# A change to a kernel

A Trainium2 kernel in Tile. Each change is traced through the code before it is run; then its result is given, and at the end why.

## The inputs

From the reference program:

~~~python
kernel_name = 'mk_sandwich_d1_jaxref_r4_4ada02'
~~~

The reference program's inputs, by name, type and shape:

~~~text
L0_attn_x: float32 [2, 2048, 256]
L0_attn_g: float32 [1]
L0_attn_uv_w: float32 [1152, 256]
L0_attn_gamma: float32 [2, 128]
L0_attn_beta: float32 [2, 128]
L0_attn_w_rel: float32 [511]
L0_attn_o_w: float32 [256, 512]
L0_attn_res_scale: float32 [256]
L0_ffn_gate_weight: float32 [32, 256]
L0_ffn_e_score_correction_bias: float32 [32]
L0_ffn_experts_gate_up: float32 [32, 256, 256]
L0_ffn_experts_down: float32 [32, 256, 128]
L0_ffn_shared_gate_w: float32 [256, 256]
L0_ffn_shared_up_w: float32 [256, 256]
L0_ffn_shared_down_w: float32 [256, 256]
~~~

## The kernel

This version passes the check below. Parts that the changes do not touch are left out, as marked.

~~~python
import math
from contextlib import ExitStack
import concourse.bass as bass
import concourse.tile as tile
from concourse import mybir
from concourse.bass import ts, ds
from concourse.masks import make_identity
from concourse._compat import with_exitstack
F32 = mybir.dt.float32
F32R = mybir.dt.float32r
BF16 = mybir.dt.bfloat16
I32 = mybir.dt.int32
AF = mybir.ActivationFunctionType
ALU = mybir.AluOpType
AX = mybir.AxisListType
PSUM = bass.MemoryType.PSUM
DRAM = bass.MemoryType.DRAM
P = 128
B, L, D = 2, 2048, 256
S = 128
E = 2 * D
NT = B * L
BLK = 512
TB = BLK // P
NB = L // BLK
NJ = L // P
NBLK = NT // BLK
DC = D // P
EC = E // P
NEXP, INNER, TOPK = 32, 128, 6
SI = 2 * INNER
# ... lines 32 to 35 left out
TOEP_LEFT = 384
TOEP_I0 = L - BLK
TOEP_COLS = TOEP_LEFT + BLK
TOEP_LEN = TOEP_COLS + P - 1
SENTINEL = -1.0e38
TAKEN = -2.0e38
REGION = NT
CAP = 768
HALF = CAP // 2
HT = HALF // P
EARLY = HALF
OV = 28
OV_LIST = 2 * P
OV_TILES = (REGION - CAP) // P
OV_MAX = 160
# ... lines 51 to 58 stand in the diff
        mybir.DependencyInfo(mybir.DependencyClass.Sync, mybir.DependencyReason.DATA),
        reason=why,
    )
def in_order(tc, later, earlier):
    tc.add_manual_dep(
        later.ins, earlier.ins.name,
        mybir.DependencyInfo(mybir.DependencyClass.NoSync, mybir.DependencyReason.DATA),
        reason="the later one waits for longer",
    )
@with_exitstack
def sandwich_kernel(ctx: ExitStack, tc: tile.TileContext, a):
    nc = tc.nc
    isq = 1.0 / math.sqrt(S)
# ... lines 72 to 80 stand in the diff
    x1_d = [dram.tile([P, TB, D], F32, name=f"x1_d{i}") for i in range(NBLK)]
    xs = dram.tile([NEXP * REGION, ROW], F32, name="xs")
    planes = [dram.tile([NT + CAP, D], F32, name=f"plane{i}") for i in range(2)]
    ov_d = dram.tile([OV_LIST, 4], F32, name="ov_d")
    def x_rows(blk):
        return a["x"][ts(blk, BLK), :].rearrange("(c p) d -> p c d", p=P)
    tctx = ExitStack()
    tok = tctx.enter_context(tc.tile_pool(name="tok", bufs=1, side="right"))
    actx = ExitStack()
    att = actx.enter_context(tc.tile_pool(name="att", bufs=1))
    pctx = ExitStack()
    proj = pctx.enter_context(tc.tile_pool(name="proj", bufs=1, side="right"))
    def x4(name):
        return tok.tile([P, TB, D], F32, tag="x4", bufs=3, name=name)
# ... lines 95 to 100 left out
    def f512(name):
        return proj.tile([P, BLK], F32, tag="f", bufs=7, name=name)
    def split(hi, lo, src, on_act=True):
        if on_act:
            nc.scalar.activation(hi, src, AF.Copy)
        else:
            nc.vector.tensor_copy(hi, src)
        nc.vector.tensor_tensor(lo, src, hi.bitcast(F32), ALU.subtract)
    def load_uv(lo, n, dc):
        raw = f512("w_uv_raw")
        nc.scalar.dma_start(out=raw[:, :n], in_=uv_w[:, dc, lo : lo + n])
        split(w_uv_h[:, dc, lo : lo + n], w_uv_l[:, dc, lo : lo + n], raw[:, :n])
    ident = const.tile([P, P], F32, name="ident")
    make_identity(nc, ident)
    gb_sb = const.tile([P, 8], F32, name="gb_sb")
    nc.sync.dma_start(out=gb_sb, in_=a["gb"])
    g_sb = const.tile([P, 1], F32, name="g_sb")
    nc.sync.dma_start(out=g_sb, in_=a["g"].partition_broadcast(P))
    for dc in range(DC):
        load_uv(2 * E, S, dc)
    for lo in (E, 0):
        for dc in range(DC):
            load_uv(lo, E, dc)
    half_neg = const.tile([P, TB], F32, name="half_neg")
    nc.gpsimd.memset(half_neg, -0.5)
    w_last = const.tile([P, 1], F32, name="w_last")
    nc.sync.dma_start(
        out=w_last, in_=a["w_pad"][TOEP_LEN - 1 : TOEP_LEN].partition_broadcast(P)
    )
    wb = const.tile([P, 1], F32, name="wb")
    nc.vector.tensor_scalar(wb, w_last, isq, None, ALU.mult)
# ... lines 132 to 140 stand in the diff
    base_bc = const.tile([P, NEXP], F32, name="base_bc")
    tokbase = const.tile([P, TB], F32, name="tokbase")
    stage = const.tile([P, TB, ROW], F32, name="stage")
    grp = const.tile([P, TB, NGROUP + 8 - TOPG], F32, name="grp")
    cand = const.tile([P, TB, NEXP + 8 - TOPK], F32, name="cand")
    mask16 = const.tile([P, TB + 1, NEXP], BF16, name="mask16")
    before = const.tile([P, TB + 1, NEXP], BF16, name="before")
    mean1, r1 = {}, {}
    pads = []
    def later_loads():
# ... lines 151 to 154 left out
        for i in range(2):
            raw = f512("w_o_raw").rearrange("p (c n) -> p c n", c=2)
            nc.sync.dma_start(out=raw, in_=o_w[:, ts(i, 2), :])
            split(w_o_h[:, ts(i, 2), :], w_o_l[:, ts(i, 2), :], raw)
        rev = x4("toep_rev").rearrange("p c d -> p (c d)")[:, :TOEP_COLS]
        w_pad = a["w_pad"]
        nc.sync.dma_start(
            out=rev, in_=bass.AP(w_pad.tensor, w_pad.offset, [[1, P], [1, TOEP_COLS]])
        )
        nc.vector.tensor_copy(toep, rev[:, ::-1])
        raw = f512("tri_raw")[:, :P]
        nc.sync.dma_start(out=raw, in_=a["tri"])
        nc.vector.tensor_copy(tri, raw)
# ... lines 168 to 176 left out
        flat = x4("pads").rearrange("p c d -> p (c d)")[:, : HT * ROW]
        pads.append(stage[:, 0:HT, :])
        pads.append(flat.rearrange("p (j r) -> p j r", j=HT))
        nc.vector.memset(pads[1], 0.0)
        for h in range(CAP // HALF):
            nc.sync.dma_start(out=pads[h][:, :, C_TOK : C_TOK + 1], in_=a["dump"][h])
    def init_region(e):
        for h in range(CAP // HALF):
            lo = e * REGION + h * HALF
            nc.sync.dma_start(
                out=xs[lo : lo + HALF, :].rearrange("(p j) r -> p j r", p=P),
                in_=pads[h],
            )
    def init_plane(i, k):
        n = (NT + CAP) // P
        lo, hi = k * n // 4, (k + 1) * n // 4
        nc.sync.dma_start(
            out=planes[i].rearrange("(p c) d -> p c d", p=P)[:, lo:hi, :],
            in_=stage[:, TB - 1 : TB, 0:D].to_broadcast([P, hi - lo, D]),
# ... lines 196 to 203 left out
    def rsqrt(x, tag, pool=small):
# ... lines 205 to 209 left out
        nc.vector.scalar_tensor_tensor(t, x, -0.5, y, ALU.mult, ALU.mult)
        nc.vector.tensor_tensor(t, t, y, ALU.mult)
        r = pool.tile([P, TB], F32, tag=tag, name=f"r_{tag}")
        nc.vector.scalar_tensor_tensor(r, t, 1.5, y, ALU.add, ALU.mult)
        return r
    def rstd(var, tag, pool=small):
        ve = small.tile([P, TB], F32, tag="ve", name=f"ve_{tag}")
        nc.vector.tensor_scalar(ve, var, EPS, None, ALU.add)
        return rsqrt(ve, tag, pool)
    def center_scale(dst, src, mean, r):
        for c in range(TB):
            ins = nc.vector.tensor_scalar(
                dst[:, c, 0:D], src[:, c, :], mean[:, c : c + 1], r[:, c : c + 1],
                ALU.subtract, ALU.mult,
            )
        return ins
    def mm3(out, l, r, first, last):
        lh, ll = l
        rh, rl = r
        nc.tensor.matmul(out, lh, rh, start=first, stop=False)
        nc.tensor.matmul(out, lh, rl, start=False, stop=False)
        nc.tensor.matmul(out, ll, rh, start=False, stop=last)
    kT, vv = {}, {}
    q_first = {}
    def project(b, ib, x_t=None):
        blk = b * NB + ib
        s = {}
        def load():
            if x_t is None:
                s["x"] = x4(f"x_p{blk}")
                nc.sync.dma_start(out=s["x"], in_=x_rows(blk))
            else:
                s["x"] = x_t
            s["ct"] = f512(f"cos{blk}")
            nc.sync.dma_start(out=s["ct"], in_=a["cosT"][:, ts(ib, BLK)])
            s["st"] = f512(f"sin{blk}")
            nc.sync.dma_start(out=s["st"], in_=a["sinT"][:, ts(ib, BLK)])
        def norm():
            xn = s["x"]
            mean, _ = stats(xn, "mv1")
# ... lines 250 to 272 left out
        def transposes():
            s["xh"] = proj.tile([P, DC, BLK], F32R, tag="xTh", name=f"xTh{blk}")
            s["xl"] = proj.tile([P, DC, BLK], F32R, tag="xTl", name=f"xTl{blk}")
            for dc in range(DC):
                pt = bank("M", 2, "pt")
# ... lines 278 to 280 left out
        def x_of(dc, sl=slice(None)):
# ... lines 282 to 319 left out
        def v_part(c):
            if c == 0:
                vv[ib] = (
                    att.tile([P, TB, E], F32R, tag=f"vh{ib}", name=f"vh{blk}"),
                    att.tile([P, TB, E], F32R, tag=f"vl{ib}", name=f"vl{blk}"),
# ... lines 325 to 331 left out
        def u_part(ec):
            pu = bank("M", 2, "pu")
# ... lines 334 to 350 left out
    scatters = []
    def after(blk, gated):
        s = {}
        def load():
            s["x"] = x4(f"x_t{blk}")
            nc.sync.dma_start(out=s["x"], in_=x_rows(blk))
# ... lines 357 to 369 left out
        def out_project(cc):
            po = bank("M", 2, "po").rearrange("p (c d) -> p c d", c=2)
# ... lines 372 to 387 left out
        def ffn_input():
# ... lines 389 to 391 left out
            ins = nc.vector.tensor_scalar(
# ... lines 393 to 395 left out
        def transposes():
            s["hT"] = s["a"].rearrange("p a b -> p (a b)").rearrange("p (c n) -> p c n", c=DC)
            for dc in range(DC):
                pt = bank("M", 2, "pth")
# ... lines 400 to 406 left out
        def gate():
            pl = bank("M", 2, "pl")[:, : TB * NEXP].rearrange("p (c e) -> p c e", c=TB)
# ... lines 409 to 416 left out
        def route():
            score = s["score"]
            bc = lambda t, shape: t.to_broadcast(shape)
# ... lines 420 to 479 left out
        def ranks():
# ... lines 481 to 492 left out
            nc.vector.tensor_tensor(
                v, pr[:, 0:n].rearrange("p (c e) -> p c e", c=TB),
                carry[:, None, :].to_broadcast([P, TB, NEXP]), ALU.add,
            )
            nc.vector.tensor_tensor(v, v, s["mask"], ALU.mult)
            nc.vector.tensor_tensor(carry, carry, pr[:, n : n + NEXP], ALU.add)
            slot = tok.tile([P, TB, 8], F32, tag="slot", name="slot")
            for t in range(TB):
                nc.vector.max(out=slot[:, t, :], in_=v[:, t, :])
            s["idx"] = idx = tok.tile([P, TB, 8], I32, tag="idx", bufs=2, name=f"idx{blk}")
            nc.vector.tensor_scalar(idx, slot, 1.0, None, ALU.subtract)
        def dispatch(c):
            for k in range(TOPK):
                ins = nc.gpsimd.indirect_dma_start(
                    out=xs,
                    out_offset=bass.IndirectOffsetOnAxis(ap=s["idx"][:, c, k : k + 1], axis=0),
                    in_=stage[:, c, :], in_offset=None,
                )
                if scatters:
                    tc.declare_no_dep(
                        ins.ins, group="dispatch", reason="each row is written once"
                    )
                tc.add_to_no_dep_group("dispatch", ins.ins)
                scatters.append(ins)
        return [
            load, res, lambda: out_project(0), lambda: out_project(1), x1, ffn_input,
            transposes, gate, route, ranks,
        ] + [(lambda c=c: dispatch(c)) for c in range(TB)]
    def weights_of(ib, q, jt):
        pq = bank("Q", 2, "pq")
        kh, kl = kT[jt // TB]
        sl = ts(jt % TB, P)
        mm3(pq, (kh[:, sl], kl[:, sl]), q, True, True)
        r = att.tile([P, BLK], F32, tag="r", bufs=3, name="r")
        at = ib * BLK - jt * P - TOEP_I0 + TOEP_LEFT
        if at >= 0:
            nc.vector.tensor_tensor(r, pq, toep[:, at : at + BLK], ALU.add)
            nc.scalar.activation(r, r, AF.Relu, scale=isq)
        else:
            nc.scalar.activation(r, pq, AF.Relu, bias=wb, scale=isq)
        nc.scalar.activation(r, r, AF.Square)
        h = att.tile([P, BLK], F32R, tag="rh", bufs=4, name="rh")
        l = att.tile([P, BLK], F32R, tag="rl", bufs=4, name="rl")
        split(h, l, r, on_act=False)
        return h, l
    AHEAD = 3
    for step in project(0, 0, x_first):
        step()
# ... lines 541 to 546 left out
    for blk in range(NBLK):
# ... lines 548 to 550 left out
        u = tok.tile([P, EC, BLK], F32, tag="u", name=f"u{blk}")
        nc.sync.dma_start(out=u, in_=u_d[blk])
        av = [bank("A", 4, f"av{blk}_{ec}") for ec in range(EC)]
        for jt in range(NJ):
# ... lines 555 to 560 left out
            while len(ahead) < min(AHEAD, NJ - jt):
                ahead.append(weights_of(ib, q, jt + len(ahead)))
            kr = ahead.pop(0)
            vh, vl = vv[jt // TB]
            for ec in range(EC):
                mm3(
                    av[ec],
                    (vh[:, jt % TB, ts(ec, P)], vl[:, jt % TB, ts(ec, P)]), kr,
                    jt == 0, jt == NJ - 1,
                )
            if jt == NJ - 4 and blk + 1 < NBLK:
                q_next = q_load(blk + 1) if (blk + 1) % NB else None
            for _ in range(3):
                if inits:
                    inits.pop(0)()
            end = max([t for t, _ in side], default=now)
            share = -(-len(side) // max(1, end - now + 1)) if side else 0
            must = max([0] + [
                -(-sum(1 for t, _ in side if t <= d) // max(1, d - now + 1))
                for d in {t for t, _ in side}
            ])
            for _ in range(min(len(side), max(share, must))):
                side.pop(0)[1]()
            now += 1
        gated = []
        for ec in range(EC):
            nc.vector.tensor_tensor(u[:, ec, :], av[ec], u[:, ec, :], ALU.mult)
        for ec in range(EC):
            h = tok.tile([P, BLK], F32R, tag="gh", bufs=EC, name=f"gh{blk}_{ec}")
            l = tok.tile([P, BLK], F32R, tag="gl", bufs=EC, name=f"gl{blk}_{ec}")
            split(h, l, u[:, ec, :])
            gated.append((h, l))
        side += [(now + 9, f) for f in after(blk, gated)]
        if blk + 1 < NBLK:
            q = q_next if (blk + 1) % NB else None
        if blk == NB:
# ... lines 597 to 602 stand in the diff
    nc = tc.nc
    bank, split, mm3, small, const = v["bank"], v["split"], v["mm3"], v["small"], v["const"]
    xs, planes, ov_d = v["xs"], v["planes"], v["ov_d"]
    hT_d, x1_d, carry, base_bc = v["hT_d"], v["x1_d"], v["carry"], v["base_bc"]
    ident, scatters, last_steps = v["ident"], v["scatters"], v["last_steps"]
    stats, rstd, center_scale = v["stats"], v["rstd"], v["center_scale"]
    wp = ctx.enter_context(tc.tile_pool(name="wp", bufs=2, reuse_waits="tile"))
    mo = ctx.enter_context(tc.tile_pool(name="mo", bufs=2, reuse_waits="tile"))
# ... lines 611 to 629 stand in the diff
    def w_dn(w):
        return w[0][:, DC, :], w[1][:, DC, :]
    last_group = [[], []]
    group_key = [None, None]
    this_group = [[], []]
    def scatter_add(pl, key, y, idx):
        ins = nc.gpsimd.indirect_dma_start(
            out=planes[pl], out_offset=bass.IndirectOffsetOnAxis(ap=idx, axis=0),
            in_=y, in_offset=None, compute_op=ALU.add,
        )
        if key != group_key[pl]:
            last_group[pl], this_group[pl], group_key[pl] = this_group[pl], [], key
        elif this_group[pl]:
            tc.declare_no_dep(
                ins.ins, group=f"{pl}_{key}", reason="an expert has each token once"
            )
        tc.add_to_no_dep_group(f"{pl}_{key}", ins.ins)
# ... lines 647 to 709 stand in the diff
        n = mo.tile([P, NEXP], F32, tag="l_n", bufs=1, name="l_n")
        nc.vector.tensor_tensor(n, carry, base_bc, ALU.subtract)
        thr = mo.tile([P, T], F32, tag="l_thr", bufs=1, name="l_thr")
        nc.sync.dma_start(out=thr, in_=a["ov_thr"].partition_broadcast(P))
        cmp = mo.tile([P, NEXP, T], F32, tag="l_cmp", bufs=1, name="l_cmp")
        nc.vector.tensor_tensor(
            cmp, n[:, :, None].to_broadcast([P, NEXP, T]),
            thr[:, None, :].to_broadcast([P, NEXP, T]), ALU.is_gt,
        )
        cnt = mo.tile([P, NEXP], F32, tag="l_cnt", bufs=1, name="l_cnt")
        nc.vector.tensor_reduce(cnt, cmp, AX.X, ALU.add)
        inc = [cnt]
        k = 1
        while k < NEXP:
            t = mo.tile([P, NEXP], F32, tag=f"l_inc{k}", bufs=1, name=f"l_inc{k}")
            nc.vector.tensor_copy(t[:, 0:k], inc[-1][:, 0:k])
            nc.vector.tensor_tensor(
                t[:, k:NEXP], inc[-1][:, k:NEXP], inc[-1][:, 0 : NEXP - k], ALU.add
            )
            inc.append(t)
            k *= 2
        upto = inc[-1]
        start = mo.tile([P, NEXP], F32, tag="l_start", bufs=1, name="l_start")
        nc.vector.tensor_tensor(start, upto, cnt, ALU.subtract)
        pos = mo.tile([P, 2], F32, tag="l_pos", bufs=1, name="l_pos")
        nc.sync.dma_start(out=pos, in_=a["ov_pos"])
        eid = mo.tile([P, NEXP], F32, tag="l_eid", bufs=1, name="l_eid")
        nc.sync.dma_start(out=eid, in_=a["ov_eid"].partition_broadcast(P))
        out = mo.tile([P, 2, 4], F32, tag="l_out", bufs=1, name="l_out")
        for c in range(2):
            p_c = pos[:, c : c + 1]
            one = mo.tile([P, NEXP], F32, tag="l_one", name="l_one")
            nc.vector.tensor_scalar(one, start, p_c, None, ALU.is_le)
            two = mo.tile([P, NEXP], F32, tag="l_two", name="l_two")
            nc.vector.tensor_scalar(two, upto, p_c, None, ALU.is_gt)
            nc.vector.tensor_tensor(one, one, two, ALU.mult)
            f = mo.tile([P, 4], F32, tag="l_f", name="l_f")
            for i, src in enumerate((eid, start, n)):
                nc.vector.tensor_tensor(two, one, src, ALU.mult)
                nc.vector.tensor_reduce(f[:, i : i + 1], two, AX.X, ALU.add)
            nc.vector.tensor_reduce(f[:, 3:4], one, AX.X, ALU.add)
            at = mo.tile([P, 3], F32, tag="l_at", name="l_at")
            nc.vector.tensor_tensor(at[:, 0:1], p_c, f[:, 1:2], ALU.subtract)
            nc.vector.tensor_scalar(
                at[:, 0:1], at[:, 0:1], float(P), float(CAP), ALU.mult, ALU.add
            )
            nc.vector.tensor_scalar(at[:, 1:2], f[:, 2:3], float(P), None, ALU.subtract)
            nc.vector.tensor_tensor(at[:, 1:2], at[:, 0:1], at[:, 1:2], ALU.min)
            nc.vector.tensor_tensor(at[:, 2:3], at[:, 0:1], at[:, 1:2], ALU.subtract)
            nc.vector.tensor_scalar(at[:, 2:3], at[:, 2:3], float(P), None, ALU.subtract)
            nc.vector.tensor_tensor(at[:, 1:3], at[:, 1:3], f[:, 3:4].to_broadcast([P, 2]), ALU.mult)
            nc.vector.tensor_copy(out[:, c, 0:1], f[:, 0:1])
            nc.vector.tensor_scalar(
                out[:, c, 1:2], f[:, 0:1], float(REGION), None, ALU.mult
            )
            nc.vector.tensor_tensor(out[:, c, 1:2], out[:, c, 1:2], at[:, 1:2], ALU.add)
            nc.vector.tensor_scalar(out[:, c, 2:3], at[:, 2:3], float(P), None, ALU.add)
            nc.vector.tensor_copy(out[:, c, 3:4], f[:, 3:4])
        nc.sync.dma_start(out=ov_d.rearrange("(c p) k -> p c k", p=P), in_=out)
        total = mo.tile([1, 1], I32, tag="l_total", bufs=1, name="l_total")
        nc.vector.tensor_copy(total, upto[0:1, NEXP - 1 : NEXP])
        lists["eid"], lists["total"] = eid, total
        lists["lane"] = pos[:, 0:1]
        bc = mo.tile([P, OV, 4], F32, tag="l_bc", bufs=1, name="l_bc")
        nc.sync.dma_start(
            out=bc, in_=ov_d[0:OV, :].rearrange("s k -> (s k)").partition_broadcast(P)
        )
# ... lines 777 to 855 stand in the diff
            skip_runtime_bounds_check_because="no input gives more of them",
        )
        with tc.If(total > OV):
            with tc.For_i(OV, total, 1) as i:
                entry = mo.tile([P, 4], F32, tag="entry", bufs=1, name="entry")
                nc.sync.dma_start(
                    out=entry,
                    in_=ov_d[ds(i, 1), :].rearrange("s k -> (s k)").partition_broadcast(P),
# ... lines 864 to 872 stand in the diff
        sh["gl"] = sh["pool"].tile([P, DC, 2 * SI], F32R, tag="sgl", bufs=1, name="sgl")
        sh["dh"] = sh["pool"].tile([P, 2, D], F32R, tag="sdh", bufs=1, name="sdh")
        sh["dl"] = sh["pool"].tile([P, 2, D], F32R, tag="sdl", bufs=1, name="sdl")
        for i, n in enumerate(("s_gateT", "s_upT", "s_dnT")):
            raw = wp.tile([P, 3, D], F32, tag="raw", name=f"sraw{i}")
            nc.sync.dma_start(out=raw[:, 0:2, :], in_=a[n].rearrange("(c p) n -> p c n", p=P))
            if i < 2:
                split(sh["gh"][:, :, ts(i, SI)], sh["gl"][:, :, ts(i, SI)], raw[:, 0:2, :])
            else:
                split(sh["dh"], sh["dl"], raw[:, 0:2, :])
    def shared(blk):
        s = {}
        def load():
            hT = sh["pool"].tile([P, DC, BLK], F32, tag="hT", name=f"hTs{blk}")
            nc.sync.dma_start(out=hT, in_=hT_d[blk])
            s["xh"] = sh["pool"].tile([P, DC, BLK], F32R, tag="sxh", name="sxh")
# ... lines 889 to 895 stand in the diff
                    mm3(
                        p_, (sh["gh"][:, dc, sl], sh["gl"][:, dc, sl]),
                        (s["xh"][:, dc, :], s["xl"][:, dc, :]), dc == 0, dc == DC - 1,
                    )
            hm = sh["pool"].tile([P, BLK], F32, tag="shm", name="shm")
            nc.scalar.activation(hm, pg, AF.Silu)
            nc.vector.tensor_tensor(hm, pu, hm, ALU.mult)
            h = sh["pool"].tile([P, BLK], F32R, tag="shh", bufs=4, name="shh")
            l = sh["pool"].tile([P, BLK], F32R, tag="shl", bufs=4, name="shl")
            split(h, l, hm)
            s[m] = h, l
# ... lines 907 to 913 stand in the diff
                        mm3(
                            po[:, c, :], (s[m][0][:, sl], s[m][1][:, sl]),
                            (sh["dh"][:, m, :], sh["dl"][:, m, :]), m == 0, m == 1,
                        )
                if cc == 0:
                    nc.scalar.activation(acc[:, ts(cc, 2), :], po, AF.Copy)
                else:
                    nc.vector.tensor_copy(acc[:, ts(cc, 2), :], po)
            for pl in range(2):
                ins = nc.gpsimd.dma_start(
                    out=acc,
                    in_=planes[pl][ts(blk, BLK), :].rearrange("(c p) d -> p c d", p=P),
                    accum_op=ALU.add,
                )
                for sc in this_group[pl] + last_group[pl]:
                    sync_dep(tc, ins, sc, "the experts' sums")
            x1 = sh["pool"].tile([P, TB, D], F32, tag="x1", name=f"x1_{blk}")
            nc.sync.dma_start(out=x1, in_=x1_d[blk])
            mean, var = stats(acc, "mvf")
            ve = small.tile([P, TB], F32, tag="ve", name="ve")
            nc.vector.tensor_scalar(ve, var, EPS, None, ALU.add)
            r = small.tile([P, TB], F32, tag="rf", name="rf")
            nc.gpsimd.tensor_tensor(r, ve, v["half_neg"], ALU.pow)
            nmr = small.tile([P, TB], F32, tag="nmr", name="nmr")
            nc.vector.scalar_tensor_tensor(nmr, mean, -1.0, r, ALU.mult, ALU.mult)
            for c in range(TB):
                one = slice(c, c + 1)
                nc.scalar.activation(
                    acc[:, c, :], acc[:, c, :], AF.Identity, bias=nmr[:, one], scale=r[:, one]
                )
            nc.vector.tensor_tensor(acc, acc, x1, ALU.add)
            nc.sync.dma_start(
# ... lines 946 to 1001 stand in the diff
        tc.tile_pool(name="fin", bufs=2, side="right", reuse_waits="tile")
    )
    load_shared()
    sb = [shared(blk) for blk in range(NBLK)]
    sb[0][0]()
    for blk in range(NBLK):
        if blk + 1 < NBLK:
            sb[blk + 1][0]()
        sb[blk][1](0)
        sb[blk][1](1)
        sb[blk][2]()
def kernel(**inputs):
# ... lines 1014 to 1020 left out
    half = S // 2
    freq = np.power(10000.0, np.arange(half, dtype=np.float64) / half).astype(np.float32)
# ... lines 1023 to 1026 left out
    lane = np.arange(P, dtype=np.float32)
    arrays = {
        "x": np.ascontiguousarray(given("L0_attn_x").reshape(NT, D)),
        "g": given("L0_attn_g"),
        "uv_wT": transposed(given("L0_attn_uv_w")),
        "gb": transposed(np.concatenate([gb, np.roll(gb, half, axis=1)], axis=0)),
# ... lines 1033 to 1045 left out
        "base": (np.arange(NEXP) * REGION + 1).astype(np.float32),
        "tokbase": lane[:, None] + P * np.arange(TB, dtype=np.float32)[None, :],
        "dump": (NT + np.arange(CAP, dtype=np.float32)).reshape(CAP // HALF, P, HT, 1),
        "ov_thr": (CAP + P * np.arange(OV_TILES)).astype(np.float32),
        "ov_pos": np.stack([lane, lane + P], axis=1),
# ... lines 1051 to 1061 left out
    args["out"] = nc.dram_tensor("out_0", (NT, D), F32, kind="ExternalOutput").ap()
# ... lines 1063 to 1065 left out
    return r.results[0]["out_0"].reshape(B, L, D)
~~~

## The check

Each version is built for the chip and then run in the instruction-level simulator with its race detector on. The run must end, and the outputs must be finite and agree with the reference within bounds. A version can fail by a data race, a semaphore race, a deadlock, NaN or inf, wrong values, a read of memory that it has not written, or a refusal by the build. The simulator fills memory that was never written with NaN and refuses most reads of bytes that still belong to an earlier tile. Tile gives a tile its slot at its first write; tiles of one tag take their slots in the order in which the code first writes them, while other ready work may be reordered; a deadlock over slots is found when the kernel is built.

## Change 1, to the kernel above

~~~diff
--- before.py
+++ after.py
@@ -51,8 +51,8 @@
 C_TOK = D
 C_W = D + 1
 ROW = D + 36
-COVER = 14
-KEPT = 7
+COVER = 12
+KEPT = 2
 def sync_dep(tc, later, earlier, why):
     tc.add_manual_dep(
         later.ins, earlier.ins.name,
@@ -72,9 +72,12 @@
     dram = ctx.enter_context(tc.tile_pool(name="dram", bufs=1, space=DRAM))
     const = ctx.enter_context(tc.tile_pool(name="const", bufs=1))
     small = ctx.enter_context(tc.tile_pool(name="small", bufs=3))
-    ps = ctx.enter_context(tc.tile_pool(name="ps", bufs=1, space=PSUM))
+    ps_m = ctx.enter_context(tc.tile_pool(name="ps_m", bufs=1, space=PSUM))
+    psctx = ExitStack()
+    ps_of = {"M": ps_m}
+    ps_of["A"] = ps_of["Q"] = psctx.enter_context(tc.tile_pool(name="ps_a", bufs=1, space=PSUM))
     def bank(tag, bufs, name):
-        return ps.tile([P, BLK], F32, tag=tag, bufs=bufs, name=name)
+        return ps_of[tag].tile([P, BLK], F32, tag=tag, bufs=bufs, name=name)
     q_d = [dram.tile([P, BLK], F32, name=f"q_d{i}") for i in range(NBLK)]
     u_d = [dram.tile([P, EC, BLK], F32, name=f"u_d{i}") for i in range(NBLK)]
     hT_d = [dram.tile([P, DC, BLK], F32, name=f"hT_d{i}") for i in range(NBLK)]
@@ -132,9 +135,9 @@
     rs_bc = const.tile([P, D], F32, name="rs_bc")
     w_gate = const.tile([P, DC, NEXP], F32, name="w_gate")
     bias_bc = const.tile([P, NEXP], F32, name="bias_bc")
-    w_o_h = const.tile([P, EC, D], F32R, name="w_o_h")
-    w_o_l = const.tile([P, EC, D], F32R, name="w_o_l")
-    toep = const.tile([P, TOEP_COLS], F32, name="toep")
+    w_o_h = tok.tile([P, EC, D], F32R, name="w_o_h")
+    w_o_l = tok.tile([P, EC, D], F32R, name="w_o_l")
+    toep = att.tile([P, TOEP_COLS], F32, name="toep")
     tri = const.tile([P, P], BF16, name="tri")
     ones = const.tile([P, P], BF16, name="ones")
     carry = const.tile([P, NEXP], F32, name="carry")
@@ -597,6 +600,10 @@
             pass
     pctx.close()
     actx.close()
+    psctx.close()
+    ps_of["A"] = ps_of["Q"] = ctx.enter_context(
+        tc.tile_pool(name="ps_e", bufs=1, space=PSUM, reuse_waits="tile")
+    )
     last_steps = [f for _, f in side]
     moe(ctx, tc, a, locals())
 def moe(ctx, tc, a, v):
@@ -611,19 +618,21 @@
     kctx = ExitStack()
     keepw = kctx.enter_context(tc.tile_pool(name="keepw", bufs=1, reuse_waits="tile"))
     wts = {}
+    raws = {}
     def load_weights(e):
-        raw = wp.tile([P, 3, D], F32, tag="raw", name=f"wraw{e}")
+        raws[e] = raw = wp.tile([P, 3, D], F32, tag="raw", bufs=3, name=f"wraw{e}")
         nc.sync.dma_start(
             out=raw[:, 0:DC, :], in_=a["e_guT"][e].rearrange("(c p) n -> p c n", p=P)
         )
         nc.sync.dma_start(out=raw[:, DC, :], in_=a["e_dnT"][e])
+    def split_weights(e):
         if e < KEPT:
             h = keepw.tile([P, 3, D], F32R, name=f"wh{e}")
             l = keepw.tile([P, 3, D], F32R, name=f"wl{e}")
         else:
-            h = wp.tile([P, 3, D], F32R, tag="wh", name=f"wh{e}")
-            l = wp.tile([P, 3, D], F32R, tag="wl", name=f"wl{e}")
-        split(h, l, raw)
+            h = wp.tile([P, 3, D], F32R, tag="wh", bufs=3, name=f"wh{e}")
+            l = wp.tile([P, 3, D], F32R, tag="wl", bufs=3, name=f"wl{e}")
+        split(h, l, raws.pop(e))
         wts[e] = h, l
     def w_gu(w, dc, sl):
         return w[0][:, dc, sl], w[1][:, dc, sl]
@@ -647,63 +656,65 @@
         for before in last_group[pl]:
             sync_dep(tc, ins, before, "sums of other experts for the same tokens")
         this_group[pl].append(ins)
-    def load_half(e, hf):
-        xe = mo.tile([P, HT, ROW], F32, tag="xe", bufs=4, name=f"xe{e}_{hf}")
-        region = xs[e * REGION + hf * HALF : e * REGION + (hf + 1) * HALF, :]
-        ins = nc.sync.dma_start(out=xe, in_=region.rearrange("(p j) r -> p j r", p=P))
-        n = (NBLK - (hf == 0 and e < COVER)) * TB * TOPK
-        assert len(scatters) >= n
-        for sc in scatters[n - TB * TOPK : n]:
-            sync_dep(tc, ins, sc, "rows that were dispatched")
-        return xe
-    def half(e, hf):
-        s = {}
-        def load():
-            s["xe"] = load_half(e, hf)
-        def t():
-            xe = s["xe"]
-            s["xh"] = mo.tile([P, DC, HALF], F32R, tag="xh", bufs=3, name="xh")
-            s["xl"] = mo.tile([P, DC, HALF], F32R, tag="xl", bufs=3, name="xl")
+    class Half:
+        def __init__(self, e, hf):
+            self.e, self.hf = e, hf
+        def load(self):
+            e, hf = self.e, self.hf
+            self.xe = mo.tile([P, HT, ROW], F32, tag="xe", bufs=6, name=f"xe{e}_{hf}")
+            region = xs[e * REGION + hf * HALF : e * REGION + (hf + 1) * HALF, :]
+            ins = nc.sync.dma_start(out=self.xe, in_=region.rearrange("(p j) r -> p j r", p=P))
+            n = (NBLK - (hf == 0 and e < COVER)) * TB * TOPK
+            assert len(scatters) >= n
+            for sc in scatters[n - TB * TOPK : n]:
+                sync_dep(tc, ins, sc, "rows that were dispatched")
+        def turn(self):
+            self.xh = mo.tile([P, DC, HALF], F32R, tag="xh", bufs=3, name="xh")
+            self.xl = mo.tile([P, DC, HALF], F32R, tag="xl", bufs=3, name="xl")
             for dc in range(DC):
                 pt = bank("M", 2, "pte")[:, :HALF]
                 for j in range(HT):
-                    nc.tensor.transpose(pt[:, ts(j, P)], xe[:, j, ts(dc, P)], ident)
-                split(s["xh"][:, dc, :], s["xl"][:, dc, :], pt)
-            s["idx"] = mo.tile([P, HT], I32, tag="idx", bufs=8, name="idx_e")
-            nc.vector.tensor_copy(s["idx"], xe[:, :, C_TOK])
-        def g():
-            w = wts[e]
-            pg = bank("A", 4, "pg")[:, :HALF]
-            pu = bank("A", 4, "pu2")[:, :HALF]
+                    nc.tensor.transpose(pt[:, ts(j, P)], self.xe[:, j, ts(dc, P)], ident)
+                split(self.xh[:, dc, :], self.xl[:, dc, :], pt)
+            self.idx = mo.tile([P, HT], I32, tag="idx", bufs=8, name="idx_e")
+            nc.vector.tensor_copy(self.idx, self.xe[:, :, C_TOK])
+        def hidden(self):
+            self.w = w = wts[self.e]
+            pg = bank("A", 3, "pg")[:, :HALF]
+            pu = bank("A", 3, "pu2")[:, :HALF]
             for p_, i in ((pg, 0), (pu, 1)):
                 for dc in range(DC):
                     mm3(
-                        p_, w_gu(w, dc, ts(i, INNER)), (s["xh"][:, dc, :], s["xl"][:, dc, :]),
+                        p_, w_gu(w, dc, ts(i, INNER)), (self.xh[:, dc, :], self.xl[:, dc, :]),
                         dc == 0, dc == DC - 1,
                     )
-            hm = mo.tile([P, HALF], F32, tag="hm", name="hm")
-            nc.scalar.activation(hm, pg, AF.Silu)
-            nc.vector.tensor_tensor(hm, pu, hm, ALU.mult)
-            s["hh"] = mo.tile([P, HALF], F32R, tag="hh", name="hh")
-            s["hl"] = mo.tile([P, HALF], F32R, tag="hl", name="hl")
-            split(s["hh"], s["hl"], hm)
-        def d():
-            w, xe = wts[e], s["xe"]
+            self.hm = mo.tile([P, HALF], F32, tag="hm", name="hm")
+            nc.scalar.activation(self.hm, pg, AF.Silu)
+            self.pu = pu
+        def gated(self):
+            nc.vector.tensor_tensor(self.hm, self.pu, self.hm, ALU.mult)
+        def parts(self):
+            self.hh = mo.tile([P, HALF], F32R, tag="hh", name="hh")
+            self.hl = mo.tile([P, HALF], F32R, tag="hl", name="hl")
+            split(self.hh, self.hl, self.hm)
+        def down(self):
+            self.po = []
             for j in range(HT):
                 if j % 2 == 0:
-                    po = bank("Q", 2, "po_e").rearrange("p (c d) -> p c d", c=2)
+                    po = bank("Q", 3, "po_e").rearrange("p (c d) -> p c d", c=2)
                 mm3(
-                    po[:, j % 2, :], (s["hh"][:, ts(j, P)], s["hl"][:, ts(j, P)]), w_dn(w),
-                    True, True,
-                )
+                    po[:, j % 2, :], (self.hh[:, ts(j, P)], self.hl[:, ts(j, P)]),
+                    w_dn(self.w), True, True,
+                )
+                self.po.append(po[:, j % 2, :])
+        def add(self):
+            e, hf = self.e, self.hf
+            for j in range(HT):
                 y = mo.tile([P, D], F32, tag="y", bufs=8, name="y")
-                wcol = xe[:, j, C_W + e : C_W + e + 1]
-                if True:
-                    nc.scalar.activation(y, po[:, j % 2, :], AF.Copy, scale=wcol)
-                else:
-                    nc.vector.tensor_scalar(y, po[:, j % 2, :], wcol, None, ALU.mult)
-                scatter_add(e % 2, f"{e}_{hf if e < COVER else 0}", y, s["idx"][:, j : j + 1])
-        return load, t, g, d
+                nc.scalar.activation(
+                    y, self.po[j], AF.Copy, scale=self.xe[:, j, C_W + e : C_W + e + 1]
+                )
+                scatter_add(e % 2, f"{e}_{hf if e < COVER else 0}", y, self.idx[:, j : j + 1])
     lists = {}
     def make_list():
         T = OV_TILES + 0
@@ -777,79 +788,76 @@
         ints = mo.tile([1, OV, 2], I32, tag="l_int", bufs=1, name="l_int")
         nc.vector.tensor_copy(ints, bc[0:1, :, 0:2])
         lists["bc"], lists["int"] = bc, ints
-    def one_tile(entry, ints, keep_order=True):
-        s = {}
-        def load():
-            with tc.issue_after(lists["issued"]) if "issued" in lists else ExitStack():
-                e = nc.sync.value_load(ints[:, 0:1], min_val=0, max_val=NEXP - 1)
-                row = nc.sync.value_load(ints[:, 1:2], min_val=0, max_val=NEXP * REGION - P)
-            s["xe"] = mo.tile([P, ROW], F32, tag="xo", name="xo")
-            ins = nc.sync.dma_start(out=s["xe"], in_=xs[ds(row, P), :])
+    class Tile:
+        def __init__(self, entry, ints):
+            self.entry, self.ints = entry, ints
+        def load(self):
+            ints = self.ints
+            e = nc.sync.value_load(ints[:, 0:1], min_val=0, max_val=NEXP - 1)
+            row = nc.sync.value_load(ints[:, 1:2], min_val=0, max_val=NEXP * REGION - P)
+            self.xe = mo.tile([P, ROW], F32, tag="xo", name="xo")
+            ins = nc.sync.dma_start(out=self.xe, in_=xs[ds(row, P), :])
             for sc in scatters[-TB * TOPK :]:
                 sync_dep(tc, ins, sc, "rows that were dispatched")
-            raw = wp.tile([P, 3, D], F32, tag="raw_o", name="wraw_o")
+            self.raw = wp.tile([P, 3, D], F32, tag="raw_o", name="wraw_o")
             nc.sync.dma_start(
-                out=raw[:, 0:DC, :],
+                out=self.raw[:, 0:DC, :],
                 in_=a["e_guT"].rearrange("e (c p) n -> p (e c) n", p=P)[:, ds(e * DC, DC), :],
             )
-            issued = nc.sync.dma_start(
-                out=raw[:, DC, :],
+            nc.sync.dma_start(
+                out=self.raw[:, DC, :],
                 in_=a["e_dnT"].rearrange("e p n -> (e p) n")[ds(e * P, P), :],
             )
-            if keep_order:
-                lists["issued"] = issued.ins
-            s["w"] = (
-                wp.tile([P, 3, D], F32R, tag="wh_o", name="wh_o"),
-                wp.tile([P, 3, D], F32R, tag="wl_o", name="wl_o"),
-            )
-            split(s["w"][0], s["w"][1], raw)
-        def t():
-            xe = s["xe"]
+        def weights(self):
+            self.w = (
+                wp.tile([P, 3, D], F32R, tag="wh_o", bufs=3, name="wh_o"),
+                wp.tile([P, 3, D], F32R, tag="wl_o", bufs=3, name="wl_o"),
+            )
+            split(self.w[0], self.w[1], self.raw)
+        def turn(self):
+            xe, entry = self.xe, self.entry
             pt = bank("M", 2, "pto")[:, : DC * P].rearrange("p (c n) -> p c n", c=DC)
             for dc in range(DC):
                 nc.tensor.transpose(pt[:, dc, :], xe[:, ts(dc, P)], ident)
-            s["xh"] = mo.tile([P, DC, P], F32R, tag="xh_o", name="xh_o")
-            s["xl"] = mo.tile([P, DC, P], F32R, tag="xl_o", name="xl_o")
-            split(s["xh"], s["xl"], pt)
-            s["idx"] = mo.tile([P, 1], I32, tag="idx_o", name="idx_o")
-            nc.vector.tensor_copy(s["idx"], xe[:, C_TOK : C_TOK + 1])
+            self.xh = mo.tile([P, DC, P], F32R, tag="xh_o", name="xh_o")
+            self.xl = mo.tile([P, DC, P], F32R, tag="xl_o", name="xl_o")
+            split(self.xh, self.xl, pt)
+            self.idx = mo.tile([P, 1], I32, tag="idx_o", bufs=4, name="idx_o")
+            nc.vector.tensor_copy(self.idx, xe[:, C_TOK : C_TOK + 1])
             sel = mo.tile([P, NEXP], F32, tag="sel", name="sel")
             nc.vector.scalar_tensor_tensor(
                 sel, lists["eid"], entry[:, 0:1], xe[:, C_W : C_W + NEXP],
                 ALU.is_equal, ALU.mult,
             )
-            s["wcol"] = mo.tile([P, 2], F32, tag="wcol", name="wcol")
-            nc.vector.tensor_reduce(s["wcol"][:, 0:1], sel, AX.X, ALU.add)
-            nc.vector.tensor_tensor(
-                s["wcol"][:, 1:2], lists["lane"], entry[:, 2:3], ALU.is_ge
-            )
-            nc.vector.tensor_tensor(
-                s["wcol"][:, 0:1], s["wcol"][:, 0:1], s["wcol"][:, 1:2], ALU.mult
-            )
-        def g():
-            pg = bank("A", 4, "pgo")[:, :D]
+            self.col = mo.tile([P, 2], F32, tag="wcol", bufs=4, name="wcol")
+            nc.vector.tensor_reduce(self.col[:, 0:1], sel, AX.X, ALU.add)
+            nc.vector.scalar_tensor_tensor(
+                self.col[:, 1:2], lists["lane"], entry[:, 2:3], self.col[:, 0:1],
+                ALU.is_ge, ALU.mult,
+            )
+        def hidden(self):
+            pg = bank("A", 3, "pgo")[:, :D]
             for dc in range(DC):
                 mm3(
-                    pg, (s["xh"][:, dc, :], s["xl"][:, dc, :]), w_gu(s["w"], dc, slice(None)),
-                    dc == 0, dc == DC - 1,
-                )
-            hm = mo.tile([P, INNER], F32, tag="hm_o", name="hm_o")
-            nc.scalar.activation(hm, pg[:, 0:INNER], AF.Silu)
-            nc.vector.tensor_tensor(hm, pg[:, INNER : 2 * INNER], hm, ALU.mult)
-            s["hm"] = hm
-        def h():
+                    pg, (self.xh[:, dc, :], self.xl[:, dc, :]),
+                    w_gu(self.w, dc, slice(None)), dc == 0, dc == DC - 1,
+                )
+            self.hm = mo.tile([P, INNER], F32, tag="hm_o", name="hm_o")
+            nc.scalar.activation(self.hm, pg[:, 0:INNER], AF.Silu)
+            nc.vector.tensor_tensor(self.hm, pg[:, INNER : 2 * INNER], self.hm, ALU.mult)
+        def parts(self):
             pt = bank("M", 2, "pth_o")[:, :P]
-            nc.tensor.transpose(pt, s["hm"], ident)
-            s["hh"] = mo.tile([P, P], F32R, tag="hh_o", name="hh_o")
-            s["hl"] = mo.tile([P, P], F32R, tag="hl_o", name="hl_o")
-            split(s["hh"], s["hl"], pt)
-        def d(pl, key):
-            po = bank("Q", 2, "po_o")[:, :D]
-            mm3(po, (s["hh"], s["hl"]), w_dn(s["w"]), True, True)
+            nc.tensor.transpose(pt, self.hm, ident)
+            self.hh = mo.tile([P, P], F32R, tag="hh_o", name="hh_o")
+            self.hl = mo.tile([P, P], F32R, tag="hl_o", name="hl_o")
+            split(self.hh, self.hl, pt)
+        def down(self):
+            self.po = bank("Q", 3, "po_o")[:, :D]
+            mm3(self.po, (self.hh, self.hl), w_dn(self.w), True, True)
+        def add(self, pl, key):
             y = mo.tile([P, D], F32, tag="y", bufs=8, name="y_o")
-            nc.vector.tensor_scalar(y, po, s["wcol"][:, 0:1], None, ALU.mult)
-            scatter_add(pl, key, y, s["idx"])
-        return load, t, g, h, d
+            nc.scalar.activation(y, self.po, AF.Copy, scale=self.col[:, 1:2])
+            scatter_add(pl, key, y, self.idx)
     def rest():
         total = nc.values_load(
             lists["total"], min_val=0, max_val=OV_MAX,
@@ -864,9 +872,9 @@
                 )
                 ints = mo.tile([1, 2], I32, tag="entry_i", bufs=1, name="entry_i")
                 nc.vector.tensor_copy(ints, entry[0:1, 0:2])
-                load, t, g, h, d = one_tile(entry, ints, keep_order=False)
-                load(), t(), g(), h()
-                d(0, "rest")
+                t = Tile(entry, ints)
+                t.load(), t.weights(), t.turn(), t.hidden(), t.parts(), t.down()
+                t.add(0, "rest")
     sh = {}
     def load_shared():
         sh["gh"] = sh["pool"].tile([P, DC, 2 * SI], F32R, tag="sgh", bufs=1, name="sgh")
@@ -889,7 +897,7 @@
             s["xl"] = sh["pool"].tile([P, DC, BLK], F32R, tag="sxl", name="sxl")
             split(s["xh"], s["xl"], hT)
         def g(m):
-            pg, pu = bank("A", 4, "pgs"), bank("A", 4, "pus")
+            pg, pu = bank("A", 3, "pgs"), bank("A", 3, "pus")
             for p_, i in ((pg, 0), (pu, 1)):
                 sl = slice(i * SI + m * INNER, i * SI + (m + 1) * INNER)
                 for dc in range(DC):
@@ -907,7 +915,7 @@
         def d():
             acc = sh["pool"].tile([P, TB, D], F32, tag="acc", bufs=3, name=f"acc{blk}")
             for cc in range(TB // 2):
-                po = bank("Q", 2, "po_s").rearrange("p (c d) -> p c d", c=2)
+                po = bank("Q", 3, "po_s").rearrange("p (c d) -> p c d", c=2)
                 for c in range(2):
                     for m in range(2):
                         sl = ts(2 * cc + c, P)
@@ -946,56 +954,78 @@
                 out=a["out"][ts(blk, BLK), :].rearrange("(c p) d -> p c d", p=P), in_=acc
             )
         return load, g, d
-    for e in range(3):
-        load_weights(e)
     units = [(e, 0) for e in range(COVER)] + [(e, 1) for e in range(COVER)]
     units += [(e, hf) for e in range(COVER, NEXP) for hf in range(2)]
-    steps = [half(e, hf) for e, hf in units]
-    for i in range(3):
-        steps[i][0]()
-    steps[0][1]()
-    steps[1][1]()
-    n = len(steps)
-    running, begun = [], []
-    first_ov = COVER + 10
-    made = False
-    for i in range(n + 1):
-        if i < n:
-            e, hf = units[i]
-            if i + 3 < n:
-                e2, hf2 = units[i + 3]
-                if e2 not in wts or (KEPT <= e2 < COVER and hf2):
-                    load_weights(e2)
-                steps[i + 3][0]()
-            if i == 1:
-                while last_steps:
-                    last_steps.pop(0)()
-            if i == COVER:
-                make_list()
-                made = True
-            if i + 2 < n:
-                steps[i + 2][1]()
-            steps[i][2]()
-        if i >= 1:
-            steps[i - 1][3]()
-        if i == first_ov - 1:
-            assert made
-            rest()
-        if made and i > first_ov:
-            tiles_done = len(running)
-            want = min(OV, -(-OV * (i - first_ov) // (n - 6 - first_ov)))
-            while len(running) < want:
-                k = len(running)
-                running.append(list(one_tile(lists["bc"][:, k, :], lists["int"][:, k, :])))
-                begun.append(i)
-            for k, (stages, at) in enumerate(zip(running, begun)):
-                while stages and (len(stages) > 5 - (i - at + 1) or i == n):
-                    f = stages.pop(0)
-                    if not stages:
-                        f((units[min(i, n) - 1][0] + 1) % 2, f"ov{k}")
-                    else:
-                        f()
-    assert len(running) == OV and not any(running)
+    halves = [Half(e, hf) for e, hf in units]
+    n = len(halves)
+    listed = COVER + 3
+    first = listed + 3
+    begin = {}
+    for k in range(OV):
+        begin[first + k * (n - 2 - first) // OV] = k
+    assert len(begin) == OV
+    tiles = []
+    def at(seq, i):
+        return seq[i] if 0 <= i < len(seq) else None
+    def load_for(i):
+        h = at(halves, i)
+        if h:
+            if has_weights(i):
+                load_weights(h.e)
+            h.load()
+    def has_weights(i):
+        e, hf = units[i]
+        return hf == 0 or KEPT <= e < COVER
+    def step(i):
+        tile_at = lambda j: tiles[begin[j]] if j in begin else None
+        if (h := at(halves, i - 1)):
+            h.parts()
+        if (h := at(halves, i - 2)):
+            h.add()
+        if (t := tile_at(i - 4)):
+            pl = (units[min(n - 1, i - 2)][0] + 1) % 2
+            t.add(pl, f"ov{begin[i - 4]}")
+        if (h := at(halves, i + 2)):
+            h.turn()
+        if (h := at(halves, i)):
+            h.hidden()
+        if (t := tile_at(i)):
+            t.turn()
+        if (t := tile_at(i - 2)):
+            t.parts()
+        if (h := at(halves, i)):
+            h.gated()
+        if (t := tile_at(i - 1)):
+            t.hidden()
+        if (h := at(halves, i - 1)):
+            h.down()
+        if (t := tile_at(i - 3)):
+            t.down()
+        load_for(i + 4)
+        if (i + 2) in begin:
+            k = begin[i + 2]
+            tiles.append(Tile(lists["bc"][:, k, :], lists["int"][:, k, :]))
+            tiles[k].load()
+        if (t := tile_at(i)):
+            t.weights()
+        if i + 2 < n and has_weights(i + 2):
+            split_weights(units[i + 2][0])
+    engines = {x.engine for x in (nc.tensor, nc.scalar, nc.vector, nc.sync)}
+    for i in range(4):
+        load_for(i)
+    while last_steps:
+        last_steps.pop(0)()
+    with tc.manual_schedule(engines=engines):
+        for i in range(2):
+            split_weights(units[i][0])
+            halves[i].turn()
+        for i in range(listed):
+            step(i)
+    make_list()
+    rest()
+    with tc.manual_schedule(engines=engines):
+        for i in range(listed, n + 5):
+            step(i)
     kctx.close()
     v["tctx"].close()
     sh["pool"] = ctx.enter_context(
~~~

### Trace

1. The hunks, in order.
- COVER goes 14→12 and KEPT 7→2.
- PSUM pool `ps` splits into `ps_m` (tag M), `ps_a` (A and Q, closed after attention) and `ps_e` (A and Q for the experts).
- `w_o_h`/`w_o_l` move to `tok`, `toep` to `att`.
- `load_weights` splits into a DMA part and `split_weights`; `raw`, `wh`, `wl` get 3 slots.
- `half` becomes class `Half`: `xe` 6 slots, A 3 banks, Q 3 banks; `po` is held from `down` to `add`.
- `one_tile` becomes class `Tile`: `wh_o`/`wl_o` 3 slots, `idx_o`/`wcol` 4; the mask multiply is fused; the scaling moves to ScalarE; `issue_after` goes.
- `rest`, `shared.g`, `shared.d`: names and bank counts only.
- The driver becomes `step(i)` inside two `manual_schedule` blocks, with `make_list()` and `rest()` between them.

2. PSUM count. Attention: M 2 + A 4 + Q 2 = 8 banks. Experts: M 2 + A 3 + Q 3 = 8. `psctx.close()` comes before `ps_e` opens, and `bank` looks up `ps_of[tag]` at call time, so `last_steps` still get M. The visible `after` steps ask for M only; the bank behind `pr` in `ranks` is left out. The counts fit.

3. Moved weights. `toep` is read only in `weights_of`, which runs before `actx.close()`. `w_o` serves `out_project`, which may sit in `last_steps`; `tok` closes at `v["tctx"].close()`, after the second block. Both are still written by `later_loads`. No read outlives its pool.

4. Do Q's three banks suffice? `down` of a half has HT=3, so it takes two banks (j=0,1 and j=2). At step i, `h.add()` for i-2 and `t.add` for i-4 come first and read everything held (2+1). Then `down` for i-1 takes two and the tile's `down` for i-3 takes one. At most 3 are live. At the `rest()` boundary half 13 holds two, and `rest` uses the third. For A: `pg` and `pu` are read by Silu and `gated` in the same step, before `t.hidden()` takes its one. All M tiles are evacuated in the method that fills them.

5. Slots of the halves. Load of i+4 comes late in step i, after `add` of i-2: live are i-1..i+4, exactly 6 `xe`. `xh` live at `turn(i+2)`: i, i+1, i+2, so 3. `hm` lasts from step h to `parts` at h+1, which precedes `hidden` there; 2 slots hold. `hh` is written and read within one step. `idx` lasts from h-2 to h+2, at most four of 8. Every earlier user precedes the slot's next writer in program order.

6. Weights. In units 0..11 each unit loads: at step i `load_for(i+4)` comes before the split of i+2, so raws i+2, i+3, i+4 are live: 3. `wh` at the end of step i: units i, i+1, i+2, as i-1's `down` ran earlier in that step: 3. Units 12 and 13 are (0,1) and (1,1), kept in `keepw`. Units 14..23 reload, and `has_weights` says so. From unit 24 on the load is for hf 0 only; the expert's last `down` is at u+2, before the split at that step's end. `raws.pop(e)` always follows its load.

7. The prologue, though: `for i in range(4): load_for(i)` loads four raws into 3 slots before any split. Is that a deadlock? wraw3's DMA waits for `split_weights(0)`, which needs only wraw0, queued earlier on sync. The split sits on ScalarE and VectorE, after `last_steps`. If those need a sync load written after wraw3, strict order would be circular; but this stretch lies outside `manual_schedule`, and ready work may pass the blocked load. Inside the block, sync's first load is unit 4's, and raws 0 and 1 are split by then. It closes unless the block demands that every earlier instruction on all its engines be issued first, which no printed line says.

8. Tiles. n=64, listed=15, first=18, `begin` at 18 + k*44//28: 18, 19, 21, 22, 24, ..., 60. All 28 are distinct. Loads at b-2 ≥ 16 fall in the second block, after `make_list`. The last add is at step 64, and the loop reaches 68. Two tiles apart is ≥3 steps, three apart ≥4. `xo` and `raw_o` (2 slots) are loaded at b-2 and read at b; the next use of the slot loads at ≥ b+1. `wh_o` is written at b, last read at b+3, rewritten at the end of ≥ b+4. `idx_o`/`wcol` are read at b+4 and rewritten at b+6. `hm_o` and `hh_o` each last one step. All hold.

9. Fused mask: (lane ≥ entry2) × col0 into col 1, and `add` scales by col 1. The value matches the earlier product. ScalarE computes `func(scale*in+bias)` with a per-partition scale, as the Trainium skill's ScalarE page states, and may read PSUM, so the operand is legal.

10. Scatter order. The tile add goes to plane (e+1)%2 of the half just added, so the two adds of an expert ≥ 12 share one key without a break on their plane. Each new key waits on `last_group`. Loads with hf=1 start at step 8, after `last_steps` filled `scatters` to 192, so the assert holds; early halves need 168. Removing `issue_after` costs nothing, as sync keeps program order in the block.

11. SBUF in the shared phase, bytes per partition, tiles rounded to 32.
- `wp`: 9216+18432+6144+18432 = 52224.
- `mo`: `xe` 21120, `xh`/`xl` 18432, `hm`/`hh`/`hl` 9216, `y` 8192, tile buffers about 10000, list tiles about 6100; near 73300.
- `fin`: 77824.
- `const`, visible: about 8900.

Together near 212200 of the 212992 that 208 KiB gives; the Trainium skill's SBUF page calls that figure approximate. `small` comes on top, and several of its tiles are in left-out lines. This is very tight and cannot be decided here. Moving `w_o` and `toep` out of `const` frees 11776 bytes for this phase. In the expert phase KEPT=2 gives back 30720 against about 22500 added.

12. `load_shared` asks for tag `raw` without `bufs`, hence 2 by default against 3. No printed line says how Tile treats that.

13. Weighing. No certain fault is found. The riskiest new access is Q reuse by `down` while `po` is held; it closes by `h.add()` and `t.add` standing before both `down` calls in `step`. Remaining risks, in the order met: a refusal over space or the `raw` count, then the four-raw prologue. A pass is the likelier forecast.

Verdict before the run: it passes the check (chance of passing: 62 in 100).

### Result

The version was refused by the build.

~~~text
AssertionError: In a pool, same tags must have the same bufs, align_bytes and offset, but bufs 2 != 3 or align_bytes 32 != 32 or offset None != None for raw
  line 1094, in kernel: sandwich_kernel(tc, args)
  line 608, in sandwich_kernel: moe(ctx, tc, a, locals())
  line 1034, in moe: load_shared()
  line 885, in load_shared: raw = wp.tile([P, 3, D], F32, tag="raw", name=f"sraw{i}")
~~~

## Trying a fix

Step 12 found this request. The message's 2 is the pool default of `wp`, taken by `load_shared` for `sraw{i}` at tag `raw`; its 3 is the `bufs=3` that the change gave `wraw{e}` in `load_weights`. Align_bytes 32 and offset None agree. The remaining caller has to name 3 too.

~~~diff
--- before.py
+++ after.py
@@ -883,5 +883,5 @@
         sh["dl"] = sh["pool"].tile([P, 2, D], F32R, tag="sdl", bufs=1, name="sdl")
         for i, n in enumerate(("s_gateT", "s_upT", "s_dnT")):
-            raw = wp.tile([P, 3, D], F32, tag="raw", name=f"sraw{i}")
+            raw = wp.tile([P, 3, D], F32, tag="raw", bufs=3, name=f"sraw{i}")
             nc.sync.dma_start(out=raw[:, 0:2, :], in_=a[n].rearrange("(c p) n -> p c n", p=P))
             if i < 2:
~~~

Both printed users of `raw` in `wp` now name 3 slots, and no bytes are added, since the tag already had three. The other expert tags agree between their printed callers. The assertion stopped the trace before placement and scheduling, so the space of the shared phase, near 212200 bytes before `small`, and the four loads of the prologue are still untested. The first is the main doubt. Chance of passing: 66 in 100.

The patched version passed the check.

The pass confirms that the two counts for `raw` were the fault, and shows that the space total and the prologue's four loads stop neither build nor run in the simulator; it does not measure how much space is left. The patched version was not run on a chip. The patch cures the fault and gives up no part of the change, and no other printed tag needs the same repair.

## Why change 1 failed

A tag names one set of slots in its pool, so each `tile()` call with that tag has to agree on `bufs`, and on align_bytes and offset too; a call that leaves `bufs` out takes the pool's default. The rule comes from the build's own assertion. Before the change both printed callers of `raw` left `bufs` out, so they agreed.

On a chip. The build refuses this version, so no program exists and nothing reaches a chip.

The trace in hindsight. Step 12 reached the exact line and the exact numbers, then closed with "No printed line says how Tile treats that", and step 13 weighed it as a mere risk behind a pass. Left unchecked was whether one tag may have two slot counts. The code pointed to the answer: the diff keeps the other tags with several printed callers equal, changing A to 3 and Q to 3 in `shared` too, while `y` has `bufs=8` in both classes. The lone mismatch was `raw`.

Step 11's space total and step 7's prologue of four raws into three slots were listed as risks. The patched version has both unchanged and passed the check, so neither was a fault there.

To carry over. When a change alters `bufs` for a tag, search for every `tile()` call with that tag in the same pool, including functions the diff does not touch, and compare the counts, with the pool's default standing in where `bufs` is omitted.
